# A change to a kernel

A Trainium2 kernel in raw Bass. Each change is traced through the code before it is run; then its result is given, and at the end why.

## The inputs

From the reference program:

~~~python
kernel_name = 'mk_audio_tower_d1_tok_audfeat768_r4_3a4d3a'
~~~

The reference program's inputs, by name, type and shape:

~~~text
x: float32 [8, 750, 192]
L0_tok_w_dw: float32 [192, 1, 7]
L0_tok_b_dw: float32 [192]
L0_tok_w_pw: float32 [192, 192, 1]
L0_tok_b_pw: float32 [192]
L0_tok_gamma: float32 [192]
L0_tok_beta: float32 [192]
L0_attn_w_qkv: float32 [192, 768]
L0_attn_temp: float32 [12, 1]
L0_attn_w_out: float32 [768, 192]
L0_attn_b_out: float32 [192]
L0_ffn_g1: float32 [192]
L0_ffn_b1: float32 [192]
L0_ffn_g2: float32 [192]
L0_ffn_b2: float32 [192]
L0_ffn_Wr: float32 [192]
L0_ffn_br: float32 []
L0_ffn_Wq: float32 [192, 192]
L0_ffn_bq: float32 [192]
L0_ffn_Wk: float32 [192, 192]
L0_ffn_bk: float32 [192]
L0_ffn_Wv: float32 [192, 192]
L0_ffn_bv: float32 [192]
L0_ffn_Wo: float32 [192, 192]
L0_ffn_bo: float32 [192]
L0_ffn_Wm: float32 [192, 192]
L0_ffn_bm: float32 [192]
L0_ffn_W1: float32 [192, 768]
L0_ffn_bf1: float32 [768]
L0_ffn_W2: float32 [768, 192]
L0_ffn_bf2: float32 [192]
~~~

## The kernel

This version passes the check below. Parts that the changes do not touch are left out, as marked.

~~~python
import concourse.bass as bass
from concourse import mybir
from contextlib import ExitStack
B, S, D, K = 8, 750, 192, 7
N = S // 2
P, T = 125, 3
C, CT = 96, 2
H1, IT = 12, 6
KF = N // 2 + 1
KL = D // 2 + 1
DV = D + 2
NE = N + 1
SEL = int(round(0.15 * N))
Q = 64
EPS = 1e-5
class Signal:
    def __init__(self, sem, per_batch):
        self.sem, self.per_batch = sem, per_batch
    def of(self, b, j=None):
        return self.sem, b * self.per_batch + (self.per_batch if j is None else j)
    def before(self, b, j=None):
        j = self.per_batch if j is None else j
        return self.sem, b * self.per_batch + (j - self.per_batch)
def audio_tower(nc, dram, out):
    fp32, bf16, fp32r = mybir.dt.float32, mybir.dt.bfloat16, mybir.dt.float32r
    ALU, ACT, AX = mybir.AluOpType, mybir.ActivationFunctionType, mybir.AxisListType
    with ExitStack() as ctx:
        def sb(name, shape, dt=fp32):
            return ctx.enter_context(nc.sbuf_tensor(name, shape, dt))
        def signal(name, per_batch=1):
            return Signal(ctx.enter_context(nc.semaphore(name)), per_batch)
# ... lines 32 to 36 left out
        ident = sb("ident_sb", [128, 128])
# ... lines 38 to 42 left out
        w_out = sb("w_out_sb", [128, IT, D])
        w_k = sb("w_k_sb", [C, 2, CT, D], fp32r)
        b_k = sb("b_k_sb", [C, CT])
        w_v = sb("w_v_sb", [C + 1, 2, CT, DV], fp32r)
        w_q = sb("w_q_sb", [C + 1, CT, D])
        w_o = sb("w_o_sb", [C + 1, CT, D])
        w_m = sb("w_m_sb", [C + 1, CT, D])
        w_mp = sb("w_mp", [C + 1, 2, CT, D], fp32r)
        q_mask = sb("q_mask_sb", [C, H1 // 2])
        later = sb("later_sb", [P, P])
        slot = sb("slot_sb", [Q, 1])
        w_1 = sb("w_1_sb", [C, 2, CT, IT * 128], fp32r)
        b_1 = sb("b_1_sb", [128, IT])
        w_2 = sb("w_2_sb", [128, 2, IT, D], fp32r)
        half3 = sb("half3", [P, 2, T])
        ones = sb("ones", [P, C])
        ones_bf = sb("ones_bf", [P, Q], bf16)
        res = sb("res", [P, T, D])
        res_q = sb("res_q", [P, T, D])
# ... lines 62 to 72 left out
        def norm_buffers(n):
            return (sb(f"st{n}", [P, T, 6]), sb(f"ag{n}", [P, T, 2]), sb(f"ve{n}", [P, T]), sb(f"rs{n}", [P, T]),
                    sb(f"gate{n}", [1, 1]))
# ... lines 76 to 106 left out
        nmax = sb("nmax", [128, IT])
        psum_p = sb("psum_p", [128, IT])
        rsum_p = sb("rsum_p", [128, IT])
        probs = sb("probs", [128, IT, NE])
        head_sel32 = probs[0:64, :, 0:128]
        w_2_32 = probs[:, :, 128:128 + D]
        w_k32 = kT[:].rearrange("c t n -> c (t n)")[:, 0:CT * D].rearrange("c (t d) -> c t d", d=D)
        w_v32 = v[0:C + 1].rearrange("c t n -> c (t n)")[:, 0:CT * (D + 1)].rearrange("c (t d) -> c t d", d=D + 1)
        probsT = sb("probsT", [P, IT, T, 128])
        cx = sb("cx", [Q, D])
        cxT = sb("cxT", [C + 1, CT, Q])
        att = sb("att", [Q, D])
        w_qkv32 = probsT[0:C].rearrange("c j t q -> c (j t q)")[:, 0:CT * IT * 128].rearrange("c (t i) -> c t i", t=CT)
        n2 = sb("n2", [P, T, D])
        h2 = sb("h2", [P, T, D])
        table_hint = sb("table_hint", [1, 1])
        gelu = sb("gelu", [128, 3, NE])
        gelu_high = sb("gelu_high", [128, IT, NE], fp32r)
        gelu_low = sb("gelu_low", [128, IT, NE], fp32r)
        res_f = sb("res_f", [P, T, D])
        y_out = res_f
        xb = ctx.enter_context(nc.psum_tensor("xb", [128, 2, 512], fp32))
        yb = ctx.enter_context(nc.psum_tensor("yb", [128, 2, 512], fp32))
        zb = ctx.enter_context(nc.psum_tensor("zb", [128, 4, 512], fp32))
# ... lines 131 to 161 left out
        sb_ready, less_done, eq_done = signal("sb_ready"), signal("less_done", T), signal("eq_done", T)
        rk_ready, putT_done = signal("rk_ready"), signal("putT_done")
        put_ready, put_done = signal("put_ready"), signal("put_done")
        pl_ready, pl_steps, pwm_ready, pwm_done = signal("pl_ready"), signal("pl_steps", 3), signal("pwm_ready"), signal("pwm_done")
        ns_ready, ns_done = signal("ns_ready"), signal("ns_done")
        q_ready, qb_done = signal("q_ready"), signal("qb_done", CT)
        ms_ready, ms_done = signal("ms_ready"), signal("ms_done")
        ql_ready, qmax_done, prob_done = signal("ql_ready", IT), signal("qmax_done", IT), signal("prob_done", IT)
        prT_ready, prT_done = signal("prT_ready", IT), signal("prT_done", IT)
        pv_ready, rsum_done, cx_done = signal("pv_ready"), signal("rsum_done"), signal("cx_done")
        cxT_ready, cxT_done = signal("cxT_ready"), signal("cxT_done")
        ao_ready, att_done = signal("ao_ready"), signal("att_done")
        mix_ready, h2_done = signal("mix_ready", 2), signal("h2_done", 2)
        hz_done, h12_done = signal("hz_done"), signal("h12_done")
        bn5, ag5, ve5, rs5 = signal("bn5"), signal("ag5"), signal("ve5"), signal("rs5")
        n2t_done, n2_done = signal("n2t_done", T), signal("n2_done", T)
        n2T_ready, n2T_high, n2T_done = signal("n2T_ready"), signal("n2T_high"), signal("n2T_done")
        gelu_high_done, gelu_low_done = signal("gelu_high_done", IT), signal("gelu_low_done", IT)
        w1_ready, gelu_done = signal("w1_ready", IT), signal("gelu_done", IT)
        w2_ready, y_done, stored = signal("w2_ready", 2), signal("y_done", 2), signal("stored", 16)
        block = ctx.enter_context(nc.Block())
        def tok(t):
            return slice(P * t, P * (t + 1))
        def chan(c):
            return slice(C * c, C * (c + 1))
        firsts = [(w_dw, "w_dw"), (w_pw, "w_pw"), (dw[C:C + 1, 0, :], "ones_row")]
        ffts = [(dft_n, "dft_n"), (dft_d, "dft_d"), (rows, "rows"), (ident, "ident"), (w_qkv32, "w_qkv"), (temp, "temp"),
                (head_mask, "head_mask"), (head_sel32, "head_sel")]
        rests = [(w_out, "w_out"), (w_k32, "w_k"), (b_k, "b_k"), (w_v32, "w_v"), (w_q, "w_q"), (w_o, "w_o"), (w_m, "w_m"),
                 (q_mask, "q_mask"), (later, "later"), (slot, "slot"), (b_1, "b_1"), (w_2_32, "w_2"),
                 (nsT[C:C + 1, 0, :], "ones_q"), (cxT[C:C + 1, 0, :], "ones_q2")]
        MEMSETS, WEIGHTS = 5, 6
        SPLIT = MEMSETS + 2 * WEIGHTS
        FILLS, SELECTORS = 5, 6
        FIRST, FFT, REST = (16 * len(x) for x in (firsts, ffts, rests))
        def pipeline(eng, step):
            step(0, None, None, 1)
            step(1, 0, None, 2)
            step(2, 1, 0, 3)
            with eng.Fori(3, B - 1) as i:
                step(i, i - 1, i - 2, i + 1)
            step(B - 1, B - 2, B - 3, None)
            step(None, B - 1, B - 2, None)
            step(None, None, B - 1, None)
        def frames(t):
            return xb[0:P, t] if t < 2 else zb[0:P, 3]
        def first(b):
            return isinstance(b, int) and b == 0
# ... lines 210 to 218 left out
            def load(b):
                sp.wait_ge(*dw_done.before(b))
                sp.dma_start(x_in[:], dram["x"][b]).then_inc(x_ready.sem, 16)
            def store(b):
                done, ring = y_done.of(b)[1], stored.before(b)[1]
                if not first(b):
                    done, ring = (v if isinstance(v, int) else sp.snap(v) for v in (done, ring))
                    sp.wait_ge(stored.sem, ring)
                sp.wait_ge(y_done.sem, done)
                sp.wait_ge(first_in.sem, FIRST)
                sp.dma_start(out[b].rearrange("(t p) d -> p t d", p=P), y_out[:]).then_inc(stored.sem, 16)
# ... lines 230 to 242 left out
        def _(dve):
# ... lines 244 to 248 left out
            def stats(src, buffers, bn):
                for t in range(T):
                    ins = dve.bn_stats(buffers[0][:, t, :], src[:, t, :])
                ins.then_inc(bn.sem, 1)
            def aggregate(b, buffers, bn, ag):
                dve.wait_ge(*bn.of(b))
                dve.memset(buffers[4][:], 0.0)
                for t in range(T):
                    ins = dve.bn_aggr(buffers[1][:, t, :], buffers[0][:, t, :])
                ins.then_inc(ag.sem, 1)
                dve.wait_ge(*ag.of(b))
            def plus_eps(buffers, ve):
                dve.tensor_scalar(buffers[2][:], buffers[1][:, :, 1], EPS, None, ALU.add).then_inc(ve.sem, 1)
            def depthwise(b, k0, k1):
                if b is None:
# ... lines 264 to 278 left out
            def pool_pairs(b):
                if not first(b):
                    dve.wait_ge(*fa_ready.before(b))
                for t in range(T):
                    dve.wait_ge(*relu_done.of(b, t + 1))
                    src = frames(t)
                    dve.scalar_tensor_tensor(out=pooled_h[:, t, :], in0=src[:, D:2 * D], scalar=0.0, in1=even[:, t, :],
                                             op0=ALU.max, op1=ALU.max).then_inc(pool_done.sem, 1)
# ... lines 287 to 299 left out
            def spectrum_center(b):
                aggregate(b, ln1, bn1, ag1)
                plus_eps(ln1, ve1)
                for t in range(T):
                    dve.scalar_tensor_tensor(out=res[:, t, :], in0=res[:, t, :], scalar=ln1[1][:, t, 0:1], in1=rows[:, 0, :],
                                             op0=ALU.subtract, op1=ALU.mult).then_inc(lnt_done.sem, 1)
            def spectrum_norm(b):
                dve.wait_ge(*rs1.of(b))
                dve.wait_ge(*lnt_done.of(b))
                for t in range(T):
                    dve.scalar_tensor_tensor(out=res[:, t, :], in0=res[:, t, :], scalar=ln1[3][:, t:t + 1], in1=rows[:, 1, :],
                                             op0=ALU.mult, op1=ALU.add).then_inc(h0_done.sem, 1)
                dve.wait_ge(*h0_done.of(b))
                stats(res, ln2, bn2)
                aggregate(b, ln2, bn2, ag2)
                plus_eps(ln2, ve2)
            def second_norm(b):
                dve.wait_ge(*rs2.of(b))
                if not first(b):
                    dve.wait_ge(*xhT_ready.before(b))
                for t in range(T):
                    dve.tensor_scalar(xh[:, t, :], res[:, t, :], ln2[1][:, t, 0:1], ln2[3][:, t:t + 1],
                                      ALU.subtract, ALU.mult).then_inc(xh_done.sem, 1)
            def front_input(b):
                for c in range(CT):
                    dve.wait_ge(*xhT_high.of(b, c + 1))
                    dve.tensor_tensor(xhT[:, 1, c, 0:N], xb[0:C, c, 0:N], xhT[:, 0, c, 0:N], ALU.subtract).then_inc(xhT_done.sem, 1)
            def token_norms(b):
                if first(b):
                    dve.tensor_tensor(head_mask[:], head_mask[:], temp[:].unsqueeze(1).to_broadcast([128, IT, H1]), ALU.mult)
                dve.wait_ge(*sq_done.of(b))
                dve.tensor_scalar(nrm[:], nrm[:], 1e-24, None, ALU.max).then_inc(rn1.sem, 1)
                dve.wait_ge(*rn1.of(b))
                dve.reciprocal(rnrm[:], nrm[:]).then_inc(rn2.sem, 1)
                dve.wait_ge(*rn2.of(b))
                dve.tensor_tensor(rhead[:], head_mask[:], rnrm[:].unsqueeze(2).to_broadcast([128, IT, H1]), ALU.mult)\
                   .then_inc(rhead_done.sem, 1)
            def token_max(b):
                dve.wait_ge(*lg_ready.of(b))
                dve.tensor_reduce(lgm[:, 0:1], xb[0:H1, 0, 0:N], AX.X, ALU.max, negate=True).then_inc(lmax_done.sem, 1)
# ... lines 340 to 353 left out
            def token_products(b, j0, j1):
                for j in range(j0, j1):
                    dve.wait_ge(*pib_ready.of(b, j + 1))
                    dve.tensor_tensor(u[:, j, :], w_s[:, j, :], xb[:, j % 2, 0:NE], ALU.mult).then_inc(u_done.sem, 1)
                    if j > 0:
                        dots_of(b, j - 1)
                if j1 == IT:
                    dots_of(b, IT - 1)
            def dots_of(b, j):
                dve.wait_ge(*u_done.of(b, j + 1))
                dve.tensor_tensor_reduce(out=junk[:, j % 2, 0:N], in0=u[:, j, 0:N], in1=w_s[:, j, 0:N], scale=1.0, scalar=0.0,
                                         op0=ALU.mult, op1=ALU.add, accum_out=dots[:, j:j + 1]).then_inc(dots_done.sem, 1)
            def scaled_weights(b):
                if first(b):
                    dve.wait_ge(rest_in.sem, REST)
                dve.wait_ge(*dots_done.of(b))
                dve.tensor_tensor(natt[:], dots[:], u[:, :, N], ALU.mult).then_inc(att_steps.sem, 1)
                dve.wait_ge(*att_steps.of(b, 1))
                dve.tensor_scalar(natt[:], natt[:], -1.0, -1.0, ALU.mult, ALU.add).then_inc(att_steps.sem, 1)
                dve.wait_ge(*att_steps.of(b, 2))
                dve.reciprocal(natt[:], natt[:]).then_inc(att_steps.sem, 1)
                dve.wait_ge(*att_steps.of(b, 3))
                dve.tensor_tensor(w_oa[:, 3:IT], w_out[:, 3:IT], natt[:, 3:IT].unsqueeze(2).to_broadcast([128, IT - 3, D]), ALU.mult)\
                   .then_inc(woa_done.sem, 1)
            def third_norm(b):
                dve.wait_ge(*hb_done.of(b))
                for k, (t0, t1) in enumerate(((0, 2), (2, 3))):
                    dve.wait_ge(*o_ready.of(b, k + 1))
                    dve.tensor_tensor(res[:, t0:t1, :], xb[0:P, k, 0:D * (t1 - t0)].rearrange("p (t d) -> p t d", d=D),
                                      res[:, t0:t1, :], ALU.add).then_inc(h1_done.sem, 1)
                dve.wait_ge(*h1_done.of(b))
                stats(res, ln3, bn3)
                aggregate(b, ln3, bn3, ag3)
                var = ln3[1][:, :, 1]
                dve.tensor_scalar(ve34[:, 0, :], var, EPS, None, ALU.add)
                dve.tensor_scalar(ve34[:, 1, :], var, 1 + EPS, EPS * EPS, ALU.mult, ALU.add).then_inc(ve3.sem, 1)
                if not first(b):
                    dve.wait_ge(*ns_ready.before(b))
                for t in range(T):
                    dve.scalar_tensor_tensor(out=nr[:, t, 0:D], in0=res[:, t, :], scalar=ln3[1][:, t, 0:1], in1=rows[:, 3, :],
                                             op0=ALU.subtract, op1=ALU.mult).then_inc(nrt_done.sem, 1)
            def third_norm_end(b):
                dve.wait_ge(*rs3.of(b))
                for t in range(T):
                    dve.wait_ge(*nrt_done.of(b, t + 1))
                    dve.scalar_tensor_tensor(out=nr[:, t, 0:D], in0=nr[:, t, 0:D], scalar=rs34[:, 1, t:t + 1], in1=rows[:, 4, :],
                                             op0=ALU.mult, op1=ALU.add).then_inc(nr_done.sem, 1)
            def block_input(b):
                if not first(b):
                    dve.wait_ge(*h2_done.before(b))
                for t in range(T):
                    dve.tensor_scalar(zed[:, t, :], res[:, t, :], ln3[1][:, t, 0:1], rs34[:, 0, t:t + 1],
                                      ALU.subtract, ALU.mult).then_inc(z_done.sem, 1)
            def pooled_row(b):
                dve.wait_ge(*pwm_high.of(b))
                dve.tensor_tensor(w_mp[C:C + 1, 1, 1, :], w_m[C:C + 1, 1, :], w_mp[C:C + 1, 0, 1, :], ALU.subtract)\
                   .then_inc(pwm_low.sem, 1)
            def routed_input(b):
                dve.wait_ge(*nT_high.of(b))
                dve.tensor_tensor(nT[0:C, 1, :, 0:N], zb[0:C, 0:2, 0:N], nT[0:C, 0, :, 0:N], ALU.subtract).then_inc(nT_done.sem, 1)
            def score_row(b):
                dve.wait_ge(*sc_row_high.of(b))
                dve.tensor_tensor(nT[C:C + 1, 1, 1, 0:N], zb[C:C + 1, 2, 0:N], nT[C:C + 1, 0, 1, 0:N], ALU.subtract)\
                   .then_inc(sc_row_done.sem, 1)
            def scores(b):
                dve.wait_ge(*sexp_done.of(b))
                dve.tensor_scalar(sexp[:], sexp[:], 1.0, None, ALU.add).then_inc(sc_steps.sem, 1)
                dve.wait_ge(*sc_steps.of(b, 1))
                dve.reciprocal(nr[:, :, D], sexp[:]).then_inc(sc_steps.sem, 1)
            def ranks(b):
# ... lines 424 to 426 left out
                for t in range(T):
                    dve.scalar_tensor_tensor(out=less[:, t, tok(t)], in0=zb[0:P, 2, tok(t)], scalar=nr[:, t, D:D + 1], in1=later[:],
                                             op0=ALU.is_equal, op1=ALU.mult).then_inc(eq_done.sem, 1)
                for t in range(T):
                    if t > 0:
# ... lines 432 to 435 left out
                    dve.scalar_tensor_tensor(out=less[:, t, tok(t)], in0=zb[0:P, 2, tok(t)], scalar=nr[:, t, D:D + 1],
                                             in1=less[:, t, tok(t)], op0=ALU.is_gt, op1=ALU.add).then_inc(less_done.sem, 1)
            def pooled_tokens(b):
                dve.wait_ge(*pl_ready.of(b))
                dve.tensor_scalar(pl_s[:], zb[0:C, 1, 2:3], 1e-6, None, ALU.add).then_inc(pl_steps.sem, 1)
                dve.wait_ge(*pl_steps.of(b, 1))
                dve.reciprocal(pl_r[:], pl_s[:]).then_inc(pl_steps.sem, 1)
                dve.wait_ge(*pl_steps.of(b, 2))
                dve.tensor_scalar(pl[:], zb[0:C, 1, 0:CT], pl_r[:], None, ALU.mult).then_inc(pl_steps.sem, 1)
            def slots(b):
                dve.wait_ge(*rk_ready.of(b))
                if not first(b):
                    dve.wait_ge(*mix_ready.before(b))
                dve.tensor_scalar(putT[:, 0:N], zb[0:Q, 3, 0:N], slot[:], None, ALU.is_equal).then_inc(putT_done.sem, 1)
            def queries(b):
                dve.wait_ge(*q_ready.of(b))
                if not first(b):
                    dve.wait_ge(*ql_ready.before(b))
                for c in range(CT):
                    dve.tensor_tensor(qb[:, c, :, :], zb[0:C, 3, Q * c:Q * c + Q].unsqueeze(1).to_broadcast([C, H1 // 2, Q]),
                                            q_mask[:].unsqueeze(2).to_broadcast([C, H1 // 2, Q]), ALU.mult).then_inc(qb_done.sem, 1)
            def attention_max(b, j):
                dve.wait_ge(*ql_ready.of(b, j + 1))
                if j == 0 and not first(b):
                    dve.wait_ge(*prob_done.before(b))
                dve.tensor_reduce(nmax[:, j:j + 1], zb[:, j % 2, 0:N], AX.X, ALU.max, negate=True).then_inc(qmax_done.sem, 1)
            def attention_sum(b):
                dve.wait_ge(*prob_done.of(b))
                dve.reciprocal(rsum_p[:], psum_p[:]).then_inc(rsum_done.sem, 1)
            def attention_context(b):
                dve.wait_ge(*rsum_done.of(b))
                dve.wait_ge(*pv_ready.of(b))
                if not first(b):
                    dve.wait_ge(*cxT_ready.before(b))
                cv = cx[:].rearrange("q (j a d) -> q j a d", j=IT, a=2)
                pv = zb[:, 0, 0:IT * 32].rearrange("q (j a d) -> q j a d", j=IT, a=2)
                dve.tensor_tensor(cv[:, :, 0, :], pv[0:Q, :, 0, :], rsum_p[0:Q, :].unsqueeze(2).to_broadcast([Q, IT, 16]), ALU.mult)
                dve.tensor_tensor(cv[:, :, 1, :], pv[Q:2 * Q, :, 1, :],
                                  rsum_p[Q:2 * Q, :].unsqueeze(2).to_broadcast([Q, IT, 16]), ALU.mult).then_inc(cx_done.sem, 1)
            def attention_out(b):
                dve.wait_ge(*ao_ready.of(b))
                dve.wait_ge(*ms_done.of(b))
                if not first(b):
                    dve.wait_ge(*mix_ready.before(b))
                dve.tensor_tensor(att[:], zb[0:Q, 1, 0:D], msel[:], ALU.subtract).then_inc(att_done.sem, 1)
            def fifth_norm(b):
                if not first(b):
                    dve.wait_ge(*h12_done.before(b))
                dve.wait_ge(*z_done.of(b))
                for k, (t0, t1) in enumerate(((0, 2), (2, 3))):
                    dve.wait_ge(*mix_ready.of(b, k + 1))
                    dve.tensor_tensor(h2[:, t0:t1, :], zb[0:P, 2 + k, 0:D * (t1 - t0)].rearrange("p (t d) -> p t d", d=D),
                                      zed[:, t0:t1, :], ALU.add).then_inc(h2_done.sem, 1)
                dve.wait_ge(*h2_done.of(b))
                stats(h2, ln5, bn5)
# ... lines 491 to 494 left out
                for t in range(T):
                    dve.scalar_tensor_tensor(out=n2[:, t, :], in0=h2[:, t, :], scalar=ln5[1][:, t, 0:1], in1=rows[:, 5, :],
                                             op0=ALU.subtract, op1=ALU.mult).then_inc(n2t_done.sem, 1)
            def fifth_norm_end(b):
                dve.wait_ge(*rs5.of(b))
                for t in range(T):
                    dve.wait_ge(*n2t_done.of(b, t + 1))
                    dve.scalar_tensor_tensor(out=n2[:, t, :], in0=n2[:, t, :], scalar=ln5[3][:, t:t + 1], in1=rows[:, 6, :],
                                             op0=ALU.mult, op1=ALU.add).then_inc(n2_done.sem, 1)
            def forward_input(b):
                dve.wait_ge(*n2T_high.of(b))
                dve.tensor_tensor(n2T[:, 1, :, 0:N], zb[0:C, 0:2, 0:N], n2T[:, 0, :, 0:N], ALU.subtract).then_inc(n2T_done.sem, 1)
            def result(b, i):
                if i == 0:
                    dve.wait_ge(*h12_done.of(b))
                t0, t1 = ((0, 2), (2, 3))[i]
                dve.wait_ge(*w2_ready.of(b, i + 1))
                dve.tensor_tensor(y_out[:, t0:t1, :], yb[0:P, i, 0:D * (t1 - t0)].rearrange("p (t d) -> p t d", d=D),
                                  res_f[:, t0:t1, :], ALU.add).then_inc(y_done.sem, 1)
            def step(p, q, r, w):
                front, middle, last = p is not None, q is not None, r is not None
# ... lines 516 to 595 left out
            def split_weight(k, parts, weight):
                high, low = (parts[:, i, ..., 0:weight.shape[-1]] if len(weight.shape) == 3 else parts[:, i] for i in range(2))
                pool.tensor_copy(high, weight).then_inc(split.sem, 1)
                pool.wait_ge(split.sem, MEMSETS + 2 * k + 1)
                pool.tensor_tensor(low, weight, high, ALU.subtract).then_inc(split.sem, 1)
            def split_gelu(b, j0, j1):
                if b is None:
                    return
                for j in range(j0, j1):
                    pool.wait_ge(*gelu_high_done.of(b, j + 1))
                    pool.tensor_tensor(gelu_low[:, j, 0:N], gelu[:, j % 3, 0:N], gelu_high[:, j, 0:N], ALU.subtract)\
                        .then_inc(gelu_low_done.sem, 1)
            split_weight(0, w_qkv, w_qkv32)
            def power(b, out_, in_, ve, rs):
                pool.wait_ge(*ve.of(b))
                pool.tensor_tensor(out_[:], in_[:], half3[:] if len(in_.shape) == 3 else half3[:, 0, :], ALU.pow).then_inc(rs.sem, 1)
# ... lines 612 to 647 left out
        def _(act):
# ... lines 649 to 651 left out
            def relu(b):
                if not first(b):
                    act.wait_ge(*xhT_ready.before(b))
                for t in range(T):
                    act.wait_ge(*pw_ready.of(b, t + 1))
                    src = frames(t)
                    act.activation(even[:, t, :], src[:, 0:D], ACT.Relu).then_inc(relu_done.sem, 1)
            def spectrum_parts(b):
                act.wait_ge(*fa_ready.of(b))
                if not first(b):
                    act.wait_ge(*o_ready.before(b))
                act.activation(fc[:, :, 0:KF], xb[0:C, :, 0:KF], ACT.Copy)
                act.activation(fs[:, :, 0:KF], xb[0:C, :, KF:2 * KF], ACT.Copy)
                act.activation(fc[:, :, KF:N], xb[0:C, :, KF - 1:0:-1], ACT.Copy)
                act.activation(fs[:, :, KF:N], xb[0:C, :, 2 * KF - 1:KF:-1], ACT.Copy, scale=-1.0).then_inc(fcs_done.sem, 1)
            def spectrum_sines(b):
                act.wait_ge(*y_ready.of(b, 1))
                act.activation(sines, xb[0:P, 1, 0:T * KL].rearrange("p (t l) -> p t l", l=KL), ACT.Copy).then_inc(sines_done.sem, 1)
            def front_input(b):
                act.wait_ge(*xhT_ready.of(b))
                if first(b):
                    act.wait_ge(split.sem, MEMSETS)
                else:
                    act.wait_ge(*qkv_ready.before(b))
                for c in range(CT):
                    act.activation(xhT[:, 0, c, 0:N], xb[0:C, c, 0:N], ACT.Copy).then_inc(xhT_high.sem, 1)
                if first(b):
                    act.wait_ge(consts.sem, FILLS)
            def squares(b, j):
                act.wait_ge(*qkv_ready.of(b, j + 1))
                if j == 0 and not first(b):
                    act.wait_ge(*dots_done.before(b))
                    act.wait_ge(*o_ready.before(b))
                act.activation(w_s[:, j, 0:N], xb[:, j % 2, 0:N], ACT.Copy)
                act.activation(w_sq[:, j, 0:N], xb[:, j % 2, 0:N], ACT.Square, accum_out=nrm[:, j:j + 1]).then_inc(sq_done.sem, 1)
            def token_exp(b):
                act.wait_ge(*lmax_done.of(b))
                act.activation(lg[:, 0:N], xb[0:H1, 0, 0:N], ACT.Exp, bias=lgm[:, 0:1], accum_out=lgm[:, 1:2]).then_inc(lexp_done.sem, 1)
            def scaled_weights(b):
                if first(b):
                    act.wait_ge(rest_in.sem, REST)
                act.wait_ge(*att_steps.of(b))
                for j in range(3):
                    ins = act.activation(w_oa[:, j, :], w_out[:, j, :], ACT.Copy, scale=natt[:, j:j + 1])
                ins.then_inc(woa_act_done.sem, 1)
            def routed_input(b):
                act.wait_ge(*nT_ready.of(b))
                if not first(b):
                    act.wait_ge(*mix_ready.before(b))
                else:
                    act.wait_ge(split.sem, SPLIT)
                act.activation(nT[0:C, 0, :, 0:N], zb[0:C, 0:2, 0:N], ACT.Copy).then_inc(nT_high.sem, 1)
            def keys_values(b):
                act.wait_ge(*k_ready.of(b))
# ... lines 706 to 710 left out
                for k, (t0, t1) in enumerate(((0, 2), (2, 3))):
                    src = zb[0:P, k, 0:DV * (t1 - t0)].rearrange("p (t d) -> p t d", d=DV)
                    act.wait_ge(*v_ready.of(b, k + 1))
                    if k == 0 and not first(b):
                        act.wait_ge(*pv_ready.before(b))
                    act.activation(sexp[:, t0:t1], src[:, :, D], ACT.Exp, scale=-1.0).then_inc(sexp_done.sem, 1)
                for k, (t0, t1) in enumerate(((0, 2), (2, 3))):
                    src = zb[0:P, k, 0:DV * (t1 - t0)].rearrange("p (t d) -> p t d", d=DV)
                    act.activation(v[:, t0:t1, :], src[:, :, 0:D], ACT.Copy).then_inc(v_done.sem, 1)
            def score_row(b):
                act.wait_ge(*less_done.of(b))
                act.activation(nT[C:C + 1, 0, 1, 0:N], zb[C:C + 1, 2, 0:N], ACT.Copy).then_inc(sc_row_high.sem, 1)
            def pooled_row(b):
                act.wait_ge(*pwm_ready.of(b))
                if not first(b):
                    act.wait_ge(*pwm_low.before(b))
                act.activation(w_m[C:C + 1, 1, :], zb[0:1, 1, 64:64 + D], ACT.Copy).then_inc(pwm_done.sem, 1)
                act.wait_ge(*pwm_done.of(b))
                act.activation(w_mp[C:C + 1, 0, 1, :], w_m[C:C + 1, 1, :], ACT.Copy).then_inc(pwm_high.sem, 1)
            def slots(b):
                act.wait_ge(*put_ready.of(b))
                act.activation(put[:], zb[0:P, 0, 0:T * Q].rearrange("p (t q) -> p t q", q=Q), ACT.Copy).then_inc(put_done.sem, 1)
            def selected(b):
                act.wait_ge(*ns_ready.of(b))
                act.activation(nsT[0:C, 0, :], zb[0:C, 3, 0:Q], ACT.Copy)
                act.activation(nsT[:, 1, :], zb[0:C + 1, 3, Q:2 * Q], ACT.Copy).then_inc(ns_done.sem, 1)
            def selected_mix(b):
                act.wait_ge(*ms_ready.of(b))
                if not first(b):
                    act.wait_ge(*att_done.before(b))
                act.activation(msel[:], zb[0:Q, 1, 0:D], ACT.Copy).then_inc(ms_done.sem, 1)
            def exponentials(b, j):
                act.wait_ge(*qmax_done.of(b, j + 1))
                if j == 0 and first(b):
                    act.wait_ge(split.sem, SPLIT)
                elif j == 0:
                    act.wait_ge(*prT_ready.before(b))
                    act.wait_ge(*rsum_done.before(b))
                act.activation(probs[:, j, 0:N], zb[:, j % 2, 0:N], ACT.Exp, bias=nmax[:, j:j + 1],
                               accum_out=psum_p[:, j:j + 1]).then_inc(prob_done.sem, 1)
            def turned(b, j):
                act.wait_ge(*prT_ready.of(b, j + 1))
                act.activation(probsT[:, j, :, :], zb[0:P, 2 + j % 2, 0:T * 128].rearrange("p (t q) -> p t q", q=128),
                               ACT.Copy).then_inc(prT_done.sem, 1)
            def context(b):
                act.wait_ge(*cxT_ready.of(b))
                act.activation(cxT[0:C, :, :], zb[0:C, 0, 0:2 * Q].rearrange("p (c q) -> p c q", q=Q), ACT.Copy).then_inc(cxT_done.sem, 1)
            def forward_input(b):
                act.wait_ge(*n2T_ready.of(b))
                if first(b):
                    act.wait_ge(split.sem, MEMSETS)
                else:
                    act.wait_ge(*w1_ready.before(b))
                act.activation(n2T[:, 0, :, 0:N], zb[0:C, 0:2, 0:N], ACT.Copy).then_inc(n2T_high.sem, 1)
            def gelus(b, j):
                act.wait_ge(*w1_ready.of(b, j + 1))
                if j >= 3:
                    act.wait_ge(*gelu_low_done.of(b, j - 2))
                act.activation(gelu[:, j % 3, 0:N], yb[:, j % 2, 0:N], ACT.Gelu, bias=b_1[:, j:j + 1]).then_inc(gelu_done.sem, 1)
                if j == 0 and not first(b):
                    act.wait_ge(*w2_ready.before(b))
                act.wait_ge(*gelu_done.of(b, j + 1))
                act.activation(gelu_high[:, j, 0:N], gelu[:, j % 3, 0:N], ACT.Copy).then_inc(gelu_high_done.sem, 1)
            def step(p, q, r, w):
                front, middle, last = p is not None, q is not None, r is not None
# ... lines 776 to 829 left out
        def _(pe):
            mm = pe.matmul
            def transposes(src, dst):
                for c in range(CT):
                    for t in range(T):
                        ins = pe.transpose(dst[0:C, c, tok(t)], src[:, t, chan(c)], ident[0:P, 0:P])
                return ins
            pe.wait_ge(first_in.sem, FIRST)
            def split_product(o, a, b, start, stop):
                for k, l in ((0, 0), (0, 1), (1, 0)):
                    ins = mm(o, a[:, k], b[:, l], start=start and k + l == 0, stop=stop and k == 1)
                return ins
# ... lines 842 to 855 left out
            def over_tokens(b):
                if first(b):
                    pe.wait_ge(fft_in.sem, FFT)
                pe.wait_ge(*pool_done.of(b))
                for c in range(CT):
                    for t in range(T):
                        ins = mm(xb[0:C, c, 0:2 * KF], pooled_h[:, t, chan(c)], dft_n[:, t, :], start=(t == 0), stop=(t == T - 1))
                ins.then_inc(fa_ready.sem, 1)
            def over_channels(b):
                pe.wait_ge(*fcs_done.of(b))
                for r, f in ((1, fs), (0, fc)):
                    for t in range(T):
                        for c in range(CT):
                            ins = mm(xb[0:P, r, KL * t:KL * t + KL], f[:, c, tok(t)], dft_d[:, r, c, :], start=(c == 0), stop=(c == 1))
                    ins.then_inc(y_ready.sem, 1)
            def front_input(b):
                pe.wait_ge(*xh_done.of(b))
                transposes(xh, xb).then_inc(xhT_ready.sem, 1)
            def qkv(b, j):
                if j == 0:
                    if first(b):
                        pe.wait_ge(split.sem, MEMSETS + 2)
                if j >= 2:
                    pe.wait_ge(*sq_done.of(b, j - 1))
                for c in range(CT):
                    if j == 0:
                        pe.wait_ge(*xhT_done.of(b, c + 1))
                    ins = split_product(xb[:, j % 2, 0:NE], w_qkv[:, :, c, 128 * j:128 * j + 128], xhT[:, :, c, :], c == 0, c == 1)
                ins.then_inc(qkv_ready.sem, 1)
            def token_logits(b):
                pe.wait_ge(*rhead_done.of(b))
                for j in range(IT):
                    ins = mm(xb[0:H1, 0, 0:N], rhead[:, j, :], w_sq[:, j, 0:N], start=(j == 0), stop=(j == IT - 1))
                ins.then_inc(lg_ready.sem, 1)
            def spread(b, j):
                if j == 0:
                    if first(b):
                        pe.wait_ge(consts.sem, SELECTORS)
                    pe.wait_ge(*pi_low_done.of(b))
                if j >= 2:
                    pe.wait_ge(*u_done.of(b, j - 1))
                mm(xb[:, j % 2, 0:NE], head_sel[:, j, :], pi_parts[:], start=True, stop=True).then_inc(pib_ready.sem, 1)
            def token_out(b):
                pe.wait_ge(*woa_done.of(b))
                pe.wait_ge(*woa_act_done.of(b))
                for t in range(T):
                    o = xb[0:P, t // 2, D * (t % 2):D * (t % 2) + D]
                    for j in range(IT):
                        ins = mm(o, u[:, j, tok(t)], w_oa[:, j, :], start=(j == 0), stop=(j == IT - 1))
                    if t:
                        ins.then_inc(o_ready.sem, 1)
            def routed_input(b):
                pe.wait_ge(*nr_done.of(b))
                if not first(b):
                    pe.wait_ge(*n2T_done.before(b))
                transposes(nr, zb).then_inc(nT_ready.sem, 1)
# ... lines 912 to 929 left out
            def score_sums(b):
                pe.wait_ge(*kT_done.of(b))
                pe.wait_ge(*sc_steps.of(b))
                for t in range(T):
                    ins = pe.transpose(zb[0:P, 2, tok(t)], nr[:, t, D:D + 1].to_broadcast([P, P]), ident[0:P, 0:P])
                ins.then_inc(sb_ready.sem, 1)
            def pooled_sums(b):
                pe.wait_ge(*v_done.of(b))
                for c in range(CT + 1):
                    for t in range(T):
                        lhs = ones[:] if c == CT else nr[:, t, chan(c)]
                        ins = mm(zb[0:C, 1, c:c + 1], lhs, nr[:, t, D:D + 1], start=(t == 0), stop=(t == T - 1))
                ins.then_inc(pl_ready.sem, 1)
            def pooled_row(b):
                pe.wait_ge(*pl_steps.of(b))
                for c in range(CT):
                    ins = mm(zb[0:1, 1, 64:64 + D], pl[:, c:c + 1], w_m[0:C, c, :], start=(c == 0), stop=(c == 1))
                ins.then_inc(pwm_ready.sem, 1)
            def ranks(b):
                pe.wait_ge(*less_done.of(b))
                for t in range(T):
                    ins = mm(zb[0:Q, 3, 0:N], ones_bf[:], less[:, t, 0:N], start=(t == 0), stop=(t == T - 1))
                ins.then_inc(rk_ready.sem, 1)
            def slots(b):
                pe.wait_ge(*putT_done.of(b))
                for t in range(T):
                    ins = mm(zb[0:P, 0, Q * t:Q * t + Q], putT[:, tok(t)], ident[0:Q, 0:Q], start=True, stop=True)
                ins.then_inc(put_ready.sem, 1)
            def selected(b):
                pe.wait_ge(*put_done.of(b))
                for c in range(CT):
                    cols = chan(0) if c == 0 else slice(C, D + 1)
                    for t in range(T):
                        ins = mm(zb[0:C + c, 3, Q * c:Q * c + Q], nr[:, t, cols], put[:, t, :], start=(t == 0), stop=(t == T - 1))
                ins.then_inc(ns_ready.sem, 1)
            def selected_products(b):
                pe.wait_ge(*ns_done.of(b))
                for k in range(CT):
                    o = zb[0:C, 3, Q * k:Q * k + Q]
                    mm(o, w_q[:, 0, chan(k)], nsT[:, 0, :], start=True, stop=False)
                    ins = mm(o, w_q[0:C, 1, chan(k)], nsT[0:C, 1, :], start=False, stop=True)
                ins.then_inc(q_ready.sem, 1)
                pe.wait_ge(*pwm_done.of(b))
                for c in range(CT):
                    ins = mm(zb[0:Q, 1, 0:D], nsT[:, c, :], w_m[:, c, :], start=(c == 0), stop=(c == 1))
                ins.then_inc(ms_ready.sem, 1)
            def logits(b, j):
                if j in (0, 3):
                    pe.wait_ge(*qb_done.of(b, 1 + j // 3))
                if j == 1:
                    pe.wait_ge(*ms_done.of(b))
                if j >= 2:
                    pe.wait_ge(*prob_done.of(b, j - 1))
                c, i = divmod(j, 3)
                mm(zb[:, j % 2, 0:N], qb[:, c, 2 * i:2 * i + 2, :].rearrange("p h q -> p (h q)"), kT[:, c, 0:N],
                   start=True, stop=True).then_inc(ql_ready.sem, 1)
            def turn(b, j):
                if j == 0:
                    pe.wait_ge(*sc_row_done.of(b))
                if j >= 2:
                    pe.wait_ge(*prT_done.of(b, j - 1))
                pe.wait_ge(*prob_done.of(b, j + 1))
                for t in range(T):
                    ins = pe.transpose(zb[0:P, 2 + j % 2, 128 * t:128 * t + 128], probs[:, j, tok(t)], ident[:])
                ins.then_inc(prT_ready.sem, 1)
            def values(b, j):
                pe.wait_ge(*prT_done.of(b, j + 1))
                for t in range(T):
                    ins = mm(zb[:, 0, 32 * j:32 * j + 32], probsT[:, j, t, :], v[:, t, 32 * j:32 * j + 32],
                             start=(t == 0), stop=(t == T - 1))
                if j == IT - 1:
                    ins.then_inc(pv_ready.sem, 1)
            def context(b):
                pe.wait_ge(*cx_done.of(b))
                for c in range(CT):
                    ins = mm(zb[0:C, 0, Q * c:Q * c + Q], cx[:, chan(c)], ident[0:Q, 0:Q], start=True, stop=True)
                ins.then_inc(cxT_ready.sem, 1)
            def attention_out(b):
                pe.wait_ge(*cxT_done.of(b))
                mm(zb[0:Q, 1, 0:D], cxT[:, 0, :], w_o[:, 0, :], start=True, stop=False)
                mm(zb[0:Q, 1, 0:D], cxT[0:C, 1, :], w_o[0:C, 1, :], start=False, stop=True).then_inc(ao_ready.sem, 1)
            def mixed(b, t):
                if t == 0:
                    pe.wait_ge(*pwm_low.of(b))
                for c in range(CT):
                    split_product(zb[0:P, 2 + t // 2, D * (t % 2):D * (t % 2) + D], nT[:, :, c, tok(t)], w_mp[:, :, c, :], c == 0, False)
            def replaced(b, t):
                if t == 0:
                    pe.wait_ge(*att_done.of(b))
                ins = mm(zb[0:P, 2 + t // 2, D * (t % 2):D * (t % 2) + D], putT[:, tok(t)], att[:], start=False, stop=True)
                if t:
                    ins.then_inc(mix_ready.sem, 1)
            def forward_input(b):
                pe.wait_ge(*n2_done.of(b))
                transposes(n2, zb).then_inc(n2T_ready.sem, 1)
            def forward_up(b, j):
                if j == 0:
                    pe.wait_ge(*n2T_done.of(b))
                    if first(b):
                        pe.wait_ge(split.sem, SPLIT)
                    else:
                        pe.wait_ge(*y_done.before(b))
                if j >= 2:
                    pe.wait_ge(*gelu_done.of(b, j - 1))
                for c in range(CT):
                    ins = split_product(yb[:, j % 2, 0:NE], w_1[:, :, c, 128 * j:128 * j + 128], n2T[:, :, c, :], c == 0, c == 1)
                ins.then_inc(w1_ready.sem, 1)
            def forward_down(b, t, j):
                if t + j == 0:
                    pe.wait_ge(*gelu_low_done.of(b))
                    pe.wait_ge(*gelu_done.of(b))
                o = yb[0:P, t // 2, D * (t % 2):D * (t % 2) + D]
                for g, l in ((gelu_high, 0), (gelu_high, 1), (gelu_low, 0)):
                    ins = mm(o, g[:, j, tok(t)], w_2[:, l, j, :], start=(j == 0 and g is gelu_high and l == 0),
                             stop=(j == IT - 1 and g is gelu_low))
                if t and j == IT - 1:
                    ins.then_inc(w2_ready.sem, 1)
            def step(p, q, r, w):
# ... lines 1048 to 1092 left out
                        if j:
                            turn(q, j - 1)
                if last:
                    for j in range(IT):
                        forward_down(r, 0, j)
                if front:
                    token_logits(p)
                if middle:
                    turn(q, IT - 1)
                for j in range(IT):
                    if middle:
                        values(q, j)
                    if last:
                        forward_down(r, 1, j)
                    if front and j >= 2:
                        spread(p, j - 2)
                if middle:
                    mixed(q, 0)
                    context(q)
                if front:
                    spread(p, 4)
                if middle:
                    mixed(q, 2)
                    attention_out(q)
                if front:
                    spread(p, 5)
                if last:
                    forward_down(r, 2, 0)
# ... lines 1121 to 1134 left out
def kernel(**inputs):
# ... lines 1136 to 1140 left out
    def tiles(w, p):
        return np.ascontiguousarray(w.reshape(-1, p, w.shape[-1]).transpose(1, 0, 2))
    def with_row(w, row):
        extra = np.stack([row, np.zeros_like(row)])[None]
        return np.concatenate([tiles(w, C), extra], 0)
# ... lines 1146 to 1150 left out
    p128, q = np.arange(128), np.arange(Q)
# ... lines 1152 to 1155 left out
    data = {
# ... lines 1157 to 1169 left out
        "w_out": tiles(a["L0_attn_w_out"], 128),
        "w_k": tiles(a["L0_ffn_Wk"], C),
        "b_k": a["L0_ffn_bk"].reshape(CT, C).T,
        "w_v": with_row(np.concatenate([a["L0_ffn_Wv"], a["L0_ffn_Wr"][:, None]], 1),
                        np.concatenate([a["L0_ffn_bv"], a["L0_ffn_br"].reshape(1)])),
        "w_q": with_row(a["L0_ffn_Wq"], a["L0_ffn_bq"]),
        "w_o": with_row(a["L0_ffn_Wo"], a["L0_ffn_bo"]),
        "w_m": with_row(a["L0_ffn_Wm"], a["L0_ffn_bm"]),
        "q_mask": 0.25 * (np.arange(C)[:, None] // 16 == np.arange(H1 // 2)).astype(f),
        "later": np.triu(np.ones((P, P), f), 1),
        "slot": np.where(q < SEL, q, -1).astype(f)[:, None],
        "w_1": tiles(a["L0_ffn_W1"], C),
        "b_1": a["L0_ffn_bf1"].reshape(IT, 128).T,
        "w_2": tiles(a["L0_ffn_W2"], 128),
        "ones_q": np.ones((1, Q), f), "ones_q2": np.ones((1, Q), f),
    }
    nc = bacc.Bacc("TRN2", target_bir_lowering=False, num_devices=1)
    arrays, dram = {}, {}
    for name, value in data.items():
        value = np.ascontiguousarray(value)
        assert value.dtype == f, name
        arrays[f"in_{name}"] = value
        dram[name] = nc.dram_tensor(f"in_{name}", value.shape, mybir.dt.float32, kind="ExternalInput").ap()
    out = nc.dram_tensor("out_0", (B, N, D), mybir.dt.float32, kind="ExternalOutput").ap()
    audio_tower(nc, dram, out)
    result = run(nc, [arrays], core_ids=[0])
    return result.results[0]["out_0"]
~~~

## The check

Each version is built for the chip and then run in the instruction-level simulator with its race detector on. The run must end, and the outputs must be finite and agree with the reference within bounds. A version can fail by a data race, a semaphore race, a deadlock, NaN or inf, wrong values, a read of memory that it has not written, or a refusal by the build. The simulator fills memory that was never written with NaN and refuses most reads of bytes that still belong to an earlier tile. The race detector takes semaphore waits and drains, with what follows from them, as order. Queue order serves between TensorE's matmuls and transposes, except in the row-tile case below; on another engine it does not order a compute instruction's write after an earlier compute instruction's read, whatever the distance. It also counts as data races, when nothing orders them, two engines on one PSUM bank and 32-partition quadrant, reads included; two matmuls from different row tiles of one tiling mode into one bank and quadrant; and two Pool instructions in which different Q7 cores both read or both write the same 16 partitions, the cores being counted from each operand's start partition. A wait on an engine's compute instruction covers its earlier compute instructions. Most reads of SBUF or PSUM bytes last written under another tensor's name are refused, padding included.

## Change 1, to the kernel above

~~~diff
--- before.py
+++ after.py
@@ -49,6 +49,9 @@
         w_m = sb("w_m_sb", [C + 1, CT, D])
         w_mp = sb("w_mp", [C + 1, 2, CT, D], fp32r)
         q_mask = sb("q_mask_sb", [C, H1 // 2])
+        parity = sb("parity_sb", [C, 2])
+        pair = sb("pair_sb", [128, 32])
+        fold = sb("fold_sb", [128, Q])
         later = sb("later_sb", [P, P])
         slot = sb("slot_sb", [Q, 1])
         w_1 = sb("w_1_sb", [C, 2, CT, IT * 128], fp32r)
@@ -113,7 +116,9 @@
         w_k32 = kT[:].rearrange("c t n -> c (t n)")[:, 0:CT * D].rearrange("c (t d) -> c t d", d=D)
         w_v32 = v[0:C + 1].rearrange("c t n -> c (t n)")[:, 0:CT * (D + 1)].rearrange("c (t d) -> c t d", d=D + 1)
         probsT = sb("probsT", [P, IT, T, 128])
-        cx = sb("cx", [Q, D])
+        spreader = sb("spreader", [128, IT, 32])
+        cx0 = sb("cx0", [C, CT, Q])
+        cx1 = sb("cx1", [C, CT, Q])
         cxT = sb("cxT", [C + 1, CT, Q])
         att = sb("att", [Q, D])
         w_qkv32 = probsT[0:C].rearrange("c j t q -> c (j t q)")[:, 0:CT * IT * 128].rearrange("c (t i) -> c t i", t=CT)
@@ -168,8 +173,8 @@
         ms_ready, ms_done = signal("ms_ready"), signal("ms_done")
         ql_ready, qmax_done, prob_done = signal("ql_ready", IT), signal("qmax_done", IT), signal("prob_done", IT)
         prT_ready, prT_done = signal("prT_ready", IT), signal("prT_done", IT)
-        pv_ready, rsum_done, cx_done = signal("pv_ready"), signal("rsum_done"), signal("cx_done")
-        cxT_ready, cxT_done = signal("cxT_ready"), signal("cxT_done")
+        pv_ready, rsum_done, spreader_done = signal("pv_ready"), signal("rsum_done"), signal("spreader_done")
+        rsT_ready, cx0_done, cx1_done, cxT_done = signal("rsT_ready"), signal("cx0_done"), signal("cx1_done"), signal("cxT_done")
         ao_ready, att_done = signal("ao_ready"), signal("att_done")
         mix_ready, h2_done = signal("mix_ready", 2), signal("h2_done", 2)
         hz_done, h12_done = signal("hz_done"), signal("h12_done")
@@ -188,7 +193,7 @@
         ffts = [(dft_n, "dft_n"), (dft_d, "dft_d"), (rows, "rows"), (ident, "ident"), (w_qkv32, "w_qkv"), (temp, "temp"),
                 (head_mask, "head_mask"), (head_sel32, "head_sel")]
         rests = [(w_out, "w_out"), (w_k32, "w_k"), (b_k, "b_k"), (w_v32, "w_v"), (w_q, "w_q"), (w_o, "w_o"), (w_m, "w_m"),
-                 (q_mask, "q_mask"), (later, "later"), (slot, "slot"), (b_1, "b_1"), (w_2_32, "w_2"),
+                 (q_mask, "q_mask"), (parity, "parity"), (pair, "pair"), (fold, "fold"), (later, "later"), (slot, "slot"), (b_1, "b_1"), (w_2_32, "w_2"),
                  (nsT[C:C + 1, 0, :], "ones_q"), (cxT[C:C + 1, 0, :], "ones_q2")]
         MEMSETS, WEIGHTS = 5, 6
         SPLIT = MEMSETS + 2 * WEIGHTS
@@ -462,16 +467,22 @@
             def attention_sum(b):
                 dve.wait_ge(*prob_done.of(b))
                 dve.reciprocal(rsum_p[:], psum_p[:]).then_inc(rsum_done.sem, 1)
+                dve.wait_ge(*rsum_done.of(b))
+                if not first(b):
+                    dve.wait_ge(*rsT_ready.before(b))
+                dve.tensor_tensor(spreader[:], rsum_p[:].unsqueeze(2).to_broadcast([128, IT, 32]),
+                                  pair[:].unsqueeze(1).to_broadcast([128, IT, 32]), ALU.mult).then_inc(spreader_done.sem, 1)
             def attention_context(b):
-                dve.wait_ge(*rsum_done.of(b))
-                dve.wait_ge(*pv_ready.of(b))
-                if not first(b):
-                    dve.wait_ge(*cxT_ready.before(b))
-                cv = cx[:].rearrange("q (j a d) -> q j a d", j=IT, a=2)
-                pv = zb[:, 0, 0:IT * 32].rearrange("q (j a d) -> q j a d", j=IT, a=2)
-                dve.tensor_tensor(cv[:, :, 0, :], pv[0:Q, :, 0, :], rsum_p[0:Q, :].unsqueeze(2).to_broadcast([Q, IT, 16]), ALU.mult)
-                dve.tensor_tensor(cv[:, :, 1, :], pv[Q:2 * Q, :, 1, :],
-                                  rsum_p[Q:2 * Q, :].unsqueeze(2).to_broadcast([Q, IT, 16]), ALU.mult).then_inc(cx_done.sem, 1)
+                dve.wait_ge(*cx0_done.of(b))
+                odd = zb[0:C, 0, 0:4 * Q].rearrange("c (k a q) -> c k a q", k=CT, a=2)[:, :, 1, :]
+                dve.scalar_tensor_tensor(out=cx1[:], in0=odd, scalar=parity[:, 1:2], in1=cx0[:],
+                                         op0=ALU.mult, op1=ALU.add).then_inc(cx1_done.sem, 1)
+                dve.wait_ge(*rsT_ready.of(b))
+                if not first(b):
+                    dve.wait_ge(*ao_ready.before(b))
+                dve.wait_ge(*cx1_done.of(b))
+                dve.tensor_tensor(cxT[0:C, :, :], zb[0:C, 0, 4 * Q:6 * Q].rearrange("c (k q) -> c k q", k=CT), cx1[:], ALU.mult)\
+                   .then_inc(cxT_done.sem, 1)
             def attention_out(b):
                 dve.wait_ge(*ao_ready.of(b))
                 dve.wait_ge(*ms_done.of(b))
@@ -753,8 +764,11 @@
                 act.activation(probsT[:, j, :, :], zb[0:P, 2 + j % 2, 0:T * 128].rearrange("p (t q) -> p t q", q=128),
                                ACT.Copy).then_inc(prT_done.sem, 1)
             def context(b):
-                act.wait_ge(*cxT_ready.of(b))
-                act.activation(cxT[0:C, :, :], zb[0:C, 0, 0:2 * Q].rearrange("p (c q) -> p c q", q=Q), ACT.Copy).then_inc(cxT_done.sem, 1)
+                act.wait_ge(*pv_ready.of(b))
+                if not first(b):
+                    act.wait_ge(*cx1_done.before(b))
+                even_rows = zb[0:C, 0, 0:4 * Q].rearrange("c (k a q) -> c k a q", k=CT, a=2)[:, :, 0, :]
+                act.activation(cx0[:], even_rows, ACT.Copy, scale=parity[:, 0:1]).then_inc(cx0_done.sem, 1)
             def forward_input(b):
                 act.wait_ge(*n2T_ready.of(b))
                 if first(b):
@@ -992,18 +1006,21 @@
                 for t in range(T):
                     ins = pe.transpose(zb[0:P, 2 + j % 2, 128 * t:128 * t + 128], probs[:, j, tok(t)], ident[:])
                 ins.then_inc(prT_ready.sem, 1)
-            def values(b, j):
-                pe.wait_ge(*prT_done.of(b, j + 1))
-                for t in range(T):
-                    ins = mm(zb[:, 0, 32 * j:32 * j + 32], probsT[:, j, t, :], v[:, t, 32 * j:32 * j + 32],
-                             start=(t == 0), stop=(t == T - 1))
-                if j == IT - 1:
+            def values(b, c):
+                pe.wait_ge(*prT_done.of(b, 3 * c + 3))
+                for t in range(T):
+                    for i in range(3):
+                        j = 3 * c + i
+                        ins = mm(zb[32 * i:32 * i + 32, 0, 128 * c:128 * c + 128], v[:, t, 32 * j:32 * j + 32], probsT[:, j, t, :],
+                                 start=(t == 0), stop=(t == T - 1))
+                if c == CT - 1:
                     ins.then_inc(pv_ready.sem, 1)
             def context(b):
-                pe.wait_ge(*cx_done.of(b))
-                for c in range(CT):
-                    ins = mm(zb[0:C, 0, Q * c:Q * c + Q], cx[:, chan(c)], ident[0:Q, 0:Q], start=True, stop=True)
-                ins.then_inc(cxT_ready.sem, 1)
+                pe.wait_ge(*spreader_done.of(b))
+                for c in range(CT):
+                    ins = mm(zb[0:C, 0, 4 * Q + Q * c:5 * Q + Q * c], spreader[:, 3 * c:3 * c + 3, :].rearrange("p j d -> p (j d)"),
+                             fold[:], start=True, stop=True)
+                ins.then_inc(rsT_ready.sem, 1)
             def attention_out(b):
                 pe.wait_ge(*cxT_done.of(b))
                 mm(zb[0:Q, 1, 0:D], cxT[:, 0, :], w_o[:, 0, :], start=True, stop=False)
@@ -1099,16 +1116,18 @@
                     token_logits(p)
                 if middle:
                     turn(q, IT - 1)
-                for j in range(IT):
+                for c in range(CT):
                     if middle:
-                        values(q, j)
+                        values(q, c)
                     if last:
-                        forward_down(r, 1, j)
-                    if front and j >= 2:
-                        spread(p, j - 2)
-                if middle:
+                        for j in range(3 * c, 3 * c + 3):
+                            forward_down(r, 1, j)
+                    if front:
+                        spread(p, 2 * c)
+                        spread(p, 2 * c + 1)
+                if middle:
+                    context(q)
                     mixed(q, 0)
-                    context(q)
                 if front:
                     spread(p, 4)
                 if middle:
@@ -1176,6 +1195,9 @@
         "w_o": with_row(a["L0_ffn_Wo"], a["L0_ffn_bo"]),
         "w_m": with_row(a["L0_ffn_Wm"], a["L0_ffn_bm"]),
         "q_mask": 0.25 * (np.arange(C)[:, None] // 16 == np.arange(H1 // 2)).astype(f),
+        "parity": (np.arange(C)[:, None] // 16 % 2 == np.arange(2)).astype(f),
+        "pair": (p128[:, None] // 64 == np.arange(32) // 16).astype(f),
+        "fold": (p128[:, None] % 64 == q).astype(f),
         "later": np.triu(np.ones((P, P), f), 1),
         "slot": np.where(q < SEL, q, -1).astype(f)[:, None],
         "w_1": tiles(a["L0_ffn_W1"], C),
@@ -1183,7 +1205,7 @@
         "w_2": tiles(a["L0_ffn_W2"], 128),
         "ones_q": np.ones((1, Q), f), "ones_q2": np.ones((1, Q), f),
     }
-    nc = bacc.Bacc("TRN2", target_bir_lowering=False, num_devices=1)
+    nc = bacc.Bacc("TRN2", target_bir_lowering=False, num_devices=1, dynamic_dma_scratch_size=4096)
     arrays, dram = {}, {}
     for name, value in data.items():
         value = np.ascontiguousarray(value)
~~~

### Trace

1. Hunks in order.
 - Buffers: `parity` [96,2], `pair` [128,32], `fold` [128,64] are added.
 - `cx` is replaced by `spreader` [128,6,32], `cx0` and `cx1` [96,2,64].
 - Semaphores: `cx_done` and `cxT_ready` go; `spreader_done`, `rsT_ready`, `cx0_done`, `cx1_done` come.
 - `rests`: three more loads.
 - DVE `attention_sum` also builds `spreader`; `attention_context` is rewritten on zb bank 0 and writes `cxT`.
 - ACT `context` reads zb bank 0 columns 0:256 into `cx0`.
 - PE `values` works per c with the operands swapped; PE `context` writes zb bank 0 columns 256:384.
 - PE `step`: two trips of c, then `context(q)` before `mixed(q, 0)`.
 - Host: three arrays, and `dynamic_dma_scratch_size=4096`.

2. Arithmetic of `values`: for c=0, i=0..2 gives j=0..2; for c=1, j=3..5. `lhsT` is `v[:, t, 32*j:32*j + 32]`, 125 by 32; the moving operand is `probsT[:, j, t, :]`, 125 by 128. The output is 32 by 128 at partition 0, 32 or 64, columns 128c to 128c+128. Row 32i+d, column 128c+64a+q holds channel 96c+32i+d for head half a. The wanted half is a = d//16, which is the row's index //16 %2, and `parity` selects exactly that. The index map is right.

3. Do the interleaved groups of `values` break accumulation? At t=0 three matmuls with start go to quadrants 0, 1 and 2; t=1 and t=2 add. The Trainium skill's PSUM page makes the cleared zero region the bank times the quadrants written, so groups in three quadrants are independent. The c=1 starts clear bits of c=0's columns, whose groups have already stopped; data stays. Column tiles at 0/32/64 are legal starts, and all three use the same full row tile, so no row-tile conflict arises.

4. Arithmetic of the normaliser. `spreader[p, j, d]` = rsum_p[p, j] where p//64 == d//16. Its slice for c is 128 by 96, `fold` is 128 by 64, and the product at row 32i+d, column q is rsum_p[64*(d//16)+q, 3c+i]. It lands at 256+64c: c=0 256:320, c=1 320:384. DVE reads `4 * Q:6 * Q`, the same columns, in k q order. The values agree.

5. Are the new constants present before they are read? `REST` is 16 times the longer list. DVE `scaled_weights(0)` waits `rest_in` at REST in batch 0's front, ahead of `attention_sum(0)`, so `pair` is there; PE sees `fold` through `spreader_done`. ACT's own `scaled_weights(0)` waits REST too, which covers `parity`. The loading loop is left out; all three names have dram entries from `data`.

6. Reuse of SBUF.
 - `spreader`: `rsT_ready.before(b)` holds the new write until PE's last read has finished.
 - `cx0`: ACT waits `cx1_done.before(b)`, its only reader.
 - `cx1`: DVE's earlier read is in the `cxT` multiply of b-1. PE's `attention_out(b-1)` waited for `cxT_done`, and `pv_ready` of b comes from a later PE instruction; ACT waits it, and DVE waits `cx0_done.of(b)`. Ordered.
 - `rsum_p`: the `spreader` read of b-1 must precede the reciprocal of b. PE `context(b-1)` waited `spreader_done`, then `logits(b)` leads through `ql_ready`, `qmax_done` and `prob_done` to that reciprocal. Ordered.
 - `cxT`: `ao_ready.before(b)` covers both reads by PE.

7. Operands: `scale=parity[:, 0:1]` is a [96,1] SBUF scalar; the scalar_tensor_tensor has one PSUM input, `odd`; the last multiply has one PSUM input with `cx1` in SBUF. The `spreader` product has two SBUF inputs, both starting at partition 0. All are fp32. Each DVE instruction here takes at most one PSUM tensor, so the PSUM page's limit holds.

8. Space: 768 bytes go; 8+128+256+768+512+512 = 2184 come, a growth of 1416 per partition, against a scratch argument now set to 4096. The total cannot be formed from the printed lines, and the growth is small.

9. Does `values` start on bank 0 while somebody still reads it? `turn(q, 5)` waits `prob_done.of(b, 6)`, so all exponentials, including j=4 on bank 0, are finished, and the maxima come before those. Closed by that wait, earlier on the PE queue.

10. Now bank 0 between PE `context` and its readers. After `values(q, 1)` increments `pv_ready`, ACT runs `act.wait_ge(*pv_ready.of(b))` and reads `zb[0:C, 0, 0:4 * Q]`, partitions 0 to 95, bank 0. DVE then waits `cx0_done` and reads the odd columns of the same bank. PE `context` waits only `spreader_done` and writes `zb[0:C, 0, 4 * Q + ...]`, same bank, same three quadrants, other columns. Do the disjoint columns help? No: the PSUM page says pairs of engines on one bank and quadrant collide even at disjoint columns, TensorE write against a reader included.

11. Does `spreader_done` imply that the reads are over? It follows `rsum_done` and `prob_done`. It cannot come after `attention_context` on the DVE queue, because that function waits `rsT_ready`, which needs `spreader_done` first. So `spreader_done` says nothing about ACT's read of `pv_ready`'s data, nor of DVE's `cx1` read. The old PE `context` waited `cx_done`, which did follow the bank's reader; that wait went with the removed block.

12. Could other waits on PE between `pv_ready` and `context(q)` supply the order? With a front, `spread(p, 2)` and `spread(p, 3)` wait `u_done.of(b, 1)` and `u_done.of(b, 2)` of the front batch. Whether DVE's `token_products` follows `attention_context` sits in left-out `step` lines. The drain step decides without them: `step(None, B - 1, B - 2, None)` has p None, q=7, r=6. PE then issues `values(7, 1)`, `forward_down(6, 1, 3)` to `forward_down(6, 1, 5)`, and `context(7)`. `forward_down` waits only when `t + j == 0`, so t=1 waits on nothing. The only wait left is `spreader_done`, and there the ACT read of bank 0 is unordered with PE's write.

13. Remaining places. After `rsT_ready` DVE reads bank 0 for `cxT`; PE next touches that bank only past `cxT_done`, through `attention_out` and what follows. Deadlock: ACT needs `pv_ready`, DVE needs `cx0_done` and then `rsT_ready`, PE needs `spreader_done`; no cycle shows, given that ACT and DVE issue orders are left out.

14. Weighing: the index maps, constants and buffer reuse hold. The PE `context` write against the ACT `cx0` read, and against the DVE `cx1` read, in zb bank 0 quadrants 0 to 2 has no ordering wait, at least in the drain step and independent of schedule. The forecast is a data race by PSUM bank conflict, with a refusal over unseen build rules or space as the lesser possibility.

Verdict before the run: it fails with a data race (chance of passing: 5 in 100).

### Result

The version failed with a data race.

~~~text
PsumBankConflict: PSUM bank conflict (core 0): PE WRITE(zb) and the earlier Activation READ(zb) both use PSUM bank 4, partitions 0-31, and nothing orders them: the earlier instruction is Activation instruction #93 and engine PE is only synchronized with Activation instructions through #92.
Prior Instruction I-1929 : ACT Activation wait:S[pv_ready]>=1 out=[dt.float32@cx0_set:[[128, 96], [1, 128]]] in=[dt.float32@zb_set:[[2048, 96], [128, 2], [1, 64]], 0, dt.float32@parity_sb_set:[[2, 96], [1, 1]], 0] func=ActivationFunctionType.Copy  update:S[cx0_done]++1
Current Instruction I-2909 :  PE Matmult wait:S[spreader_done]>=1 out=[dt.float32@zb_set+256:[[2048, 96], [1, 64]]] in=[dt.float32@fold_sb_set:[[64, 128], [1, 64]], dt.float32@spreader_set:[[192, 128], [1, 96]]] start_tensor_calc=True stop_tensor_calc=True tile_size=(128, 128) tile_position=(0, 0) 
~~~

## Trying a fix

Steps 10 to 12 found it: Activation instruction #93, the `cx0` copy (I-1929), against the PE product of `spreader` and `fold` (I-2909), bank 4 being `zb` bank 0. PE `context` needs a wait on `cx1_done`, which covers both the `cx0` copy and DVE's `odd` read.

~~~diff
--- before.py
+++ after.py
@@ -1018,4 +1018,5 @@
             def context(b):
                 pe.wait_ge(*spreader_done.of(b))
+                pe.wait_ge(*cx1_done.of(b))
                 for c in range(CT):
                     ins = mm(zb[0:C, 0, 4 * Q + Q * c:5 * Q + Q * c], spreader[:, 3 * c:3 * c + 3, :].rearrange("p j d -> p (j d)"),
~~~

`cx1_done` follows DVE's read, which waited for `cx0_done`, so both bank readers finish before PE writes columns 256 to 383. DVE raises it before waiting on `rsT_ready`, so those three lines form no cycle. The risk is queue order in the left-out `step` lines: PE `context` sits behind `spread(p, 3)`, which needs two front products, and DVE may block on `rsT_ready` before issuing the second. That, or a hidden later race, is less likely than a pass. Chance of passing: 82 in 100.

The patched version passed the check.

The run confirms that the added wait removes the race without a deadlock, so the feared blocking on `rsT_ready` did not occur; that fear was a guess at left-out `step` lines. The patched version was not run on a chip. The patch cures the fault and keeps the whole change. It gives up the overlap of PE's normaliser product with the two reads. `xb`, `yb` and `zb` take all eight PSUM banks, so the other place to mend would be a bank of theirs that is idle at that point.

## Why change 1 failed

The PSUM page and the check both judge by bank and 32-partition quadrant: a TensorE write has to be ordered against every other engine's access there, whatever the columns. Before the change, `cx_done` followed DVE's reads of the bank, and PE `context` waited for it.

A run on the chip would be harmed when the two overlap: the PSUM page measured such pairs raising `PSUM_COLLISION`, with readers mostly getting wrong data.

The trace in hindsight. The forecast was right. Steps 10 to 12 decided it: same bank and quadrants, and `spreader_done` independent of both readers. Step 12 argued from the drain step alone because the front's order is left out. The message, with `pv_ready`>=1 and `spreader_done`>=1, shows batch 0 as the middle, so the front's `u_done` waits did not order the pair there either.

Step 5 rested on left-out `step` lines for `scaled_weights(0)` coming before the first use, and step 8 formed no total; the patched version keeps the change's loads and buffers and passed, which supports both. Step 13's finding of no cycle holds with the added wait as well. Step 10's second pair, DVE's `odd` read against the same PE write, is not in the message; in the patched version the wait on `cx1_done` orders that pair too.

To carry over. When a TensorE write moves into the PSUM bank of an earlier result, check that it is ordered against every other engine's access to that bank and quadrant, even at other columns, and look at which wait the removed code used for that.
